# A change to a kernel

A Trainium2 kernel in raw Bass. Each change is traced through the code before it is run; then its result is given, and at the end why.

## The inputs

From the reference program:

~~~python
kernel_name = 'mk_audio_tower_d2_tok_audfeat512_r4_2c2135'
~~~

The reference program's inputs, by name, type and shape:

~~~text
x: float32 [16, 256, 128]
L0_tok_w_compress: float32 [64, 128, 1]
L0_tok_b_compress: float32 [64]
L0_tok_w_main: float32 [64, 64, 3]
L0_tok_b_main: float32 [64]
L0_tok_w_expand: float32 [128, 64, 1]
L0_tok_b_expand: float32 [128]
L0_tok_g_conv_norm: float32 [128]
L0_tok_b_conv_norm: float32 [128]
L0_tok_w_ff1: float32 [64, 128]
L0_tok_b_ff1: float32 [64]
L0_tok_w_ff2: float32 [128, 64]
L0_tok_b_ff2: float32 [128]
L0_tok_g_ff_norm: float32 [128]
L0_tok_b_ff_norm: float32 [128]
L0_attn_mk_w: float32 [128, 128]
L0_attn_mv_w: float32 [128, 128]
L0_attn_ln_g: float32 [128]
L0_attn_ln_b: float32 [128]
L0_attn_in_proj_w: float32 [512, 128]
L0_attn_conv_w: float32 [256, 4]
L0_attn_conv_b: float32 [256]
L0_attn_x_proj_w: float32 [40, 256]
L0_attn_dt_proj_w: float32 [256, 8]
L0_attn_dt_proj_b: float32 [256]
L0_attn_A_log: float32 [256, 16]
L0_attn_D: float32 [256]
L0_attn_out_proj_w: float32 [128, 256]
L0_ffn_router_w: float32 [128, 8]
L0_ffn_router_b: float32 [8]
L0_ffn_gate_up_proj: float32 [8, 128, 512]
L0_ffn_gate_up_proj_bias: float32 [8, 512]
L0_ffn_down_proj: float32 [8, 256, 128]
L0_ffn_down_proj_bias: float32 [8, 128]
L1_attn_ip_w: float32 [128, 128]
L1_attn_ip_b: float32 [128]
L1_attn_fw_ln_g: float32 [2, 128]
L1_attn_fw_ln_b: float32 [2, 128]
L1_attn_fw_slow_w: float32 [2, 1544, 128]
L1_attn_fw_out_w: float32 [2, 128, 512]
L1_attn_ff_ln_g: float32 [128]
L1_attn_ff_ln_b: float32 [128]
L1_attn_ff_w1: float32 [512, 128]
L1_attn_ff_b1: float32 [512]
L1_attn_ff_w2: float32 [128, 512]
L1_attn_ff_b2: float32 [128]
L1_ffn_gate_w: float32 [8, 128]
L1_ffn_w1: float32 [8, 128, 128]
L1_ffn_b1: float32 [8, 128]
L1_ffn_w2: float32 [8, 128, 128]
L1_ffn_b2: float32 [8, 128]
L1_ffn_sw1: float32 [128, 128]
L1_ffn_sb1: float32 [128]
L1_ffn_sw2: float32 [128, 128]
L1_ffn_sb2: float32 [128]
~~~

## The kernel

This version passes the check below. Parts that the changes do not touch are left out, as marked.

~~~python
from contextlib import ExitStack
import numpy as np
import concourse.bass as bass
from concourse import mybir
F32 = mybir.dt.float32
U32 = mybir.dt.uint32
BF16 = mybir.dt.bfloat16
ALU = mybir.AluOpType
ACT = mybir.ActivationFunctionType
AX = mybir.AxisListType.X
B, S, H = 16, 256, 128
L = S - 2
# ... lines 13 to 15 left out
C = L // 2
BN = H // 2
E = 8
# ... lines 19 to 21 left out
DR = 8
NH, D = 8, 64
FF = 512
EPS = 1e-5
LANES = 2
# ... lines 27 to 31 left out
        self.nc, self.ins, self.out = nc, ins, out
# ... lines 33 to 42 left out
        semaphore = self.nc.alloc_semaphore(f"{tag}_loaded")
# ... lines 44 to 49 left out
        for tile, source, semaphore in self.to_load:
# ... lines 51 to 62 left out
def work_out(engine, *counts):
    for count in counts:
        if not isinstance(count, int):
            engine.to_reg(count)
def cols(t, width):
    return bass.ds(t * width, width)
def token_mixer(k):
    nc = k.nc
    N = 2 * S
    with ExitStack() as ctx:
        def sb(name, shape):
            return ctx.enter_context(nc.sbuf_tensor(name, shape, F32))
# ... lines 75 to 83 left out
        x = sb("x_in", [H, B * S])
# ... lines 85 to 89 left out
        scale = [sb(f"scale{u}", [H, N]) for u in lanes]
        normed = [sb(f"normed{u}", [H, N]) for u in lanes]
        second = [sb(f"second{u}", [H, N]) for u in lanes]
# ... lines 93 to 207 left out
def norm_pe(pe, k, ln, i, source, ready, squares, acc, at, var, n=512):
# ... lines 209 to 217 left out
def norm_act(act, k, ln, i, squares, scale, acc, at, var, n=512):
# ... lines 219 to 230 left out
def norm_dve(dve, ln, i, scale, acc, at, out, n=512):
    for u in range(len(out)):
        dve.wait_ge(ln["scale"], i + u + 1)
        dst = out[u] if n != 512 else out[u][:, 0:n]
# ... lines 235 to 247 left out
def block_norm(k):
# ... lines 249 to 251 left out
    with ExitStack() as ctx:
        lanes = range(WIDE)
        squares = [ctx.enter_context(nc.sbuf_tensor(f"{name}_sq{u}", [H, W2], F32)) for u in lanes]
        scale = [ctx.enter_context(nc.sbuf_tensor(f"{name}_scale{u}", [H, W2], F32)) for u in lanes]
# ... lines 256 to 278 left out
def router(k, tag, w, b, loaded, scores):
    nc = k.nc
    NC = T // C
    with ExitStack() as ctx:
        def sb(name, shape, dt=F32):
            return ctx.enter_context(nc.sbuf_tensor(f"{tag}_{name}", shape, dt))
# ... lines 285 to 289 left out
        first, second = sb("first", [C, NC, 1]), sb("second", [C, NC, 1])
# ... lines 291 to 295 left out
        turned = [ctx.enter_context(nc.psum_tensor(f"{tag}_turned{n}", [128, 512], F32)) for n in range(4)]
# ... lines 297 to 317 left out
        def _(act):
# ... lines 319 to 321 left out
            for t in range(NT):
                act.wait_ge(turned_done, t + 1)
                at = slice(t * W2, (t + 1) * W2)
# ... lines 325 to 328 left out
        def _(dve):
# ... lines 330 to 356 left out
            for c in range(NC):
                ins = dve.max(best[:, c, :], logits[:, c, :])
            link(ins)
            for c in range(NC):
                ins = dve.max_index(where[:, c, :], best[:, c, :], logits[:, c, :])
# ... lines 362 to 386 left out
            for at in PARTS:
                link(dve.tensor_copy(parted[:, :, :], whole[:, :, :]))
                ins = dve.tensor_copy(wide[:, :, at:at + E], parted[:, :, :])
# ... lines 390 to 413 left out
def external_attention(k, xm):
    nc = k.nc
    with ExitStack() as ctx:
        def sb(name, shape, dt=F32):
            return ctx.enter_context(nc.sbuf_tensor(f"ea_{name}", shape, dt))
# ... lines 419 to 427 left out
        turned = [sb(f"turned{u}", [128, W2]) for u in lanes]
        squares = [sb(f"squares{u}", [H, W2]) for u in lanes]
        scale = [sb(f"scale{u}", [H, W2]) for u in lanes]
# ... lines 431 to 531 left out
def mamba(k, xm, weights, loaded):
    nc = k.nc
    HV = range(2)
    with ExitStack() as ctx:
        def sb(name, shape, dt=F32):
            return ctx.enter_context(nc.sbuf_tensor(f"ma_{name}", shape, dt))
# ... lines 538 to 547 left out
        rest, dtr = sb("rest", [128, W2]), sb("dtr", [DR, W2])
        soft = [sb(f"soft{h}", [H, W2]) for h in HV]
        da = [[sb(f"da{h}{n}", [H, 2, L + 1]) for n in range(4)] for h in HV]
        state = [sb(f"state{n}", [H, 2, L + 1]) for n in range(4)]
# ... lines 552 to 674 left out
        def _(act):
# ... lines 676 to 678 left out
            for h in HV:
                act.wait_ge(turned_w, h + 1)
                act.activation(w_tap[:, :, h, :], p[h][:, :].rearrange("p (t d) -> p t d", t=4),
                               ACT.Copy).then_inc(taps, 1)
# ... lines 683 to 693 left out
            def keep_rank(t):
                act.wait_ge(s["dtr_sum"], t + 1)
                act.activation(dtr[:, :], p[1][0:DR, 0:W2], ACT.Copy).then_inc(s["dtr"], 1)
            def softplus(t, q):
# ... lines 698 to 702 left out
                for h in HV:
                    act.wait_ge(s["abs"], 2 * t + h + 1)
                    act.activation(soft[h][:, :], soft[h][:, :], ACT.Exp, scale=-1.0)\
                        .then_inc(s["exp"], 1)
                for h in HV:
                    act.wait_ge(s["exp"], 2 * t + h + 1)
# ... lines 709 to 714 left out
            def tile(t, u, before, more):
# ... lines 716 to 720 left out
                for n in range(DS):
                    for h in HV:
                        act.wait_ge(s["scan"], done + 2 * n - 7 + h if n >= 4 else done)
                        act.activation(da[h][n % 4][:, :, 1:L + 1], two(dt[u][h][:, :]), ACT.Exp,
                                       scale=a[:, h, n:n + 1]).then_inc(s["da"], 1)
# ... lines 726 to 752 left out
        def _(dve):
# ... lines 754 to 797 left out
            def add(t):
                dve.wait_ge(s["out"], t + 1)
                dve.tensor_tensor(k.h[:, cols(t, W2)], p[0][:, 0:W2], k.h[:, cols(t, W2)], ALU.add)\
                    .then_inc(s["added"], 1)
# ... lines 802 to 835 left out
def run_experts0(k, weights, loaded):
    nc = k.nc
    with ExitStack() as ctx:
        def sb(name, shape, dt=F32):
            return ctx.enter_context(nc.sbuf_tensor(f"ex0_{name}", shape, dt))
# ... lines 841 to 858 left out
        def _(pe):
            pe.wait_ge(loaded, 64)
            with pe.Fori(0, NT) as t:
# ... lines 862 to 868 left out
                for n, (e, j) in enumerate(halves):
# ... lines 870 to 885 left out
                    if n == 0:
                        pe.wait_ge(s["added"], t)
# ... lines 888 to 893 left out
        def _(act):
            act.wait_ge(ready, 2)
            with act.Fori(0, NT) as t:
                done = t * NHF
                for n, (e, j) in enumerate(halves):
# ... lines 899 to 901 left out
                    act.activation(sig[j][:, :], gate[j][:, 0:W2], ACT.Sigmoid,
                                   bias=gate_scaled[:, e, j:j + 1], scale=1.702).then_inc(s["sig"], 1)
        @block.vector
        def _(dve):
# ... lines 906 to 910 left out
            with dve.Fori(0, NT) as t:
# ... lines 912 to 928 left out
                dve.tensor_tensor(k.h[:, cols(t, W2)], total[:, 0:W2], k.h[:, cols(t, W2)], ALU.add)\
                    .then_inc(s["added"], 1)
# ... lines 931 to 945 left out
def input_projection(k, weights, loaded):
    nc = k.nc
    with ExitStack() as ctx:
        def sb(name, shape, dt=F32):
            return ctx.enter_context(nc.sbuf_tensor(f"ip_{name}", shape, dt))
# ... lines 951 to 955 left out
        scale = [sb(f"scale{u}", [H, W2]) for u in lanes]
        acc = [[ctx.enter_context(nc.psum_tensor(f"ip_p{u}_{n}", [128, 512], F32)) for n in range(2)]
               for u in lanes]
        projected, added, affine = sem("projected"), sem("added"), sem("affine")
# ... lines 960 to 977 left out
        def _(dve):
            dve.wait_ge(loaded, 32)
            with dve.Fori(0, NT // WIDE) as step:
                i = step * WIDE
                xn = [k.xn[:, cols(i + u, W2)] for u in lanes]
                for u in lanes:
                    dve.wait_ge(projected, i + u + 1)
                    dve.tensor_scalar(k.r[:, cols(i + u, W2)], acc[u][0][:, 0:W2], vec[:, 0:1], None,
                                      ALU.add).then_inc(added, 1)
# ... lines 987 to 991 left out
def feed_forward(k, weights, loaded):
    nc = k.nc
    NB = FF // H
    with ExitStack() as ctx:
        def sb(name, shape, dt=F32):
            return ctx.enter_context(nc.sbuf_tensor(f"ff_{name}", shape, dt))
# ... lines 998 to 1002 left out
        scale = [sb(f"scale{u}", [H, W2]) for u in lanes]
# ... lines 1004 to 1007 left out
        s = {n: sem(n) for n in ("affine1", "up", "relu", "down", "added", "affine2")}
# ... lines 1009 to 1014 left out
        def _(pe):
            pe.wait_ge(loaded, 48)
            with pe.Fori(0, NT // WIDE) as step:
# ... lines 1018 to 1021 left out
                for n in range(NB):
                    for u in lanes:
                        if n == 0:
                            pe.wait_ge(s["affine1"], i + u + 1)
                        else:
                            pe.wait_ge(s["relu"], i * NB + (n - 1) * WIDE + u + 1)
                        pe.matmul(acc[u][n % 2][:, 0:W2], w1[:, n, :], normed[u][:, :],
                                  start=True, stop=True).then_inc(s["up"], 1)
                for u in lanes:
                    pe.wait_ge(s["relu"], (i + WIDE) * NB)
# ... lines 1032 to 1038 left out
        def _(act):
            act.wait_ge(loaded, 48)
            with act.Fori(0, NT // WIDE) as step:
                i = step * WIDE
                norm_act(act, k, ln[0], i, squares, scale, acc, 0, 1, W2)
                for n in range(NB):
                    for u in lanes:
                        act.wait_ge(s["up"], i * NB + n * WIDE + u + 1)
# ... lines 1047 to 1050 left out
        def _(dve):
            dve.wait_ge(loaded, 48)
            with dve.Fori(0, NT // WIDE) as step:
# ... lines 1054 to 1060 left out
                for u in lanes:
                    r = k.r[:, cols(i + u, W2)]
                    dve.wait_ge(s["down"], i + u + 1)
                    dve.scalar_tensor_tensor(r, acc[u][0][:, 0:W2], vec[:, 4:5], r, ALU.add, ALU.add)\
                        .then_inc(s["added"], 1)
# ... lines 1066 to 1070 left out
def fast_weights(k, layer, weights, loaded, n_loaded):
    nc = k.nc
    tag = f"fw{layer}"
    NP = NH // 2
    BLOCK = 32
    NB = 128 // BLOCK
    LANES_OF = NB * LANES * NH
    with ExitStack() as ctx:
        def sb(name, shape, dt=F32):
            return ctx.enter_context(nc.sbuf_tensor(f"{tag}_{name}", shape, dt))
# ... lines 1081 to 1088 left out
        both = lambda name, shape: [per(f"{name}{parity}_", shape) for parity in range(2)]
        top = {n: per("top_" + n, [C, NH, 1]) for n in "kq"}
        total = {n: per("total_" + n, [C, NH, 1]) for n in "kq"}
        q_rows = per("q_rows", [128, NH, D])
        beta = sb("beta", [C, LANES, NH, 1])
        kb_scale = per("kb_scale", [C, NH, 1])
        kb = per("kb", [128, NH, D])
        k_t = per("k_t", [128, NP, 128])
        lane_a = sb("lane_a", [2 * LANES_OF, BLOCK, BLOCK])
        lane_x = sb("lane_x", [2 * LANES_OF, BLOCK // 2, BLOCK])
        lane_p = sb("lane_p", [2 * LANES_OF, BLOCK // 2, BLOCK])
        k_rows = both("k_rows", [128, NH, D])
        rhs = both("rhs", [128, NH, D])
        kb_t = both("kb_t", [128, NP, 128])
# ... lines 1103 to 1108 stand in the diff
        out_t = sb("out_t", [128, NP, L])
        bank = ctx.enter_context(nc.psum_tensor(f"{tag}_p", [128, 8, 512], F32))
        a_dram = nc.dram_tensor(f"{tag}_a_dram", (NB, LANES * NH, BLOCK, BLOCK), F32).ap()
        x_dram = nc.dram_tensor(f"{tag}_x_dram", (NB, LANES * NH, BLOCK, BLOCK), F32).ap()
        heads = lambda ap: ap.rearrange("p (h d) -> p h d", h=NH)
# ... lines 1114 to 1120 stand in the diff
        cleared = sem("cleared")
        s = {n: sem(n) for n in (
            "copied", "proj_k", "proj_q", "proj_v", "proj_beta", "top_k", "top_q", "shift_k", "shift_q",
            "exp_k", "exp_q", "total_k", "total_q", "recip_k", "recip_q", "rows_k", "rows_q",
# ... lines 1125 to 1133 stand in the diff
        def stages(eng, stage):
            stage(0, 0, True, False, False)
            stage(1, 1, True, True, False)
            with eng.Fori(0, (B - 2) // 2) as step:
                first = step * 2
                stage(first + 2, 0, True, True, True)
                stage(first + 3, 1, True, True, True)
            stage(B, B % 2, False, True, True)
            stage(B + 1, (B + 1) % 2, False, False, True)
        @block.sync
        def _(sp):
            lanes_of = lambda f: slice(f * LANES_OF, (f + 1) * LANES_OF)
            def stage(b, par, prepares, substitutes, finishes):
                if substitutes:
                    x_written, solved_before = b * 32, b * 2 - 2
                    work_out(sp, b, x_written, solved_before)
                    sp.wait_ge(inverted[-1], b)
                    for f in range(2):
# ... lines 1152 to 1161 stand in the diff
                    sp.wait_ge(s["a_t"], chunks_ready)
                    for g in range(NB):
                        sp.dma_start(a_dram[g].rearrange("n j i -> j n i"),
                                     a_t[par][rows_of(g), :, :, :, rows_of(g)].rearrange("j u r p i -> j (u r p) i"))\
                            .then_inc(s["a_out"], 16)
                    sp.wait_ge(s["a_out"], a_written)
                    for f in range(2):
                        sp.dma_start(lane_a[lanes_of(f)], a_dram.rearrange("g n j i -> (g n) j i"))\
                            .then_inc(s["a_in"], 16)
            stages(sp, stage)
            sp.wait_ge(s["x_in"], B * 16 * NB)
        @block.gpsimd
        def _(pool):
            for u in chunks:
                for t in (k_rows[0][u], k_rows[1][u], q_rows[u], kb[u], rhs[0][u], rhs[1][u]):
                    pool.memset(t[:, :, :], 0.0)
            pool.memset(x_t[:, :, :, :, :], 0.0).then_inc(cleared, 1)
            pool.wait_ge(cleared, 1)
            pool.wait_ge(loaded, n_loaded)
            pool.tensor_copy(xs[:, :], k.xn[:, cols(0, L)]).then_inc(s["copied"], 1)
            wide = lambda ap: ap.to_broadcast([C, NH, D])
            def stage(b, par, prepares, substitutes, finishes):
# ... lines 1184 to 1186 left out
                for u in chunks:
                    pool.wait_ge(s["kb_scale"], c + u + 1)
                    pool.tensor_tensor(kb[u][0:C], k_rows[par][u][0:C], wide(kb_scale[u][:, :, :]), ALU.mult)\
# ... lines 1190 to 1192 left out
                for u in chunks:
                    pool.wait_ge(s["recip_q"], c + u + 1)
                    pool.tensor_tensor(q_rows[u][0:C], q_rows[u][0:C], wide(total["q"][u][:, :, :]), ALU.mult)\
                        .then_inc(s["rows_q"], 1)
# ... lines 1197 to 1202 left out
                pool.tensor_copy(xs[:, :], k.xn[:, cols((b + 1) % B, L)]).then_inc(s["copied"], 1)
                for u in chunks:
                    pool.wait_ge(s["qk_copied"], c + u + 1)
                    pool.tensor_tensor(qk[par][u][:, 1], qk[par][u][:, 1],
                                       lower.to_broadcast([128, NP, 128]), ALU.mult).then_inc(s["qk_odd"], 1)
            stages(pool, stage)
        @block.tensor
        def _(pe):
            pe.wait_ge(loaded, n_loaded)
            pe.wait_ge(cleared, 1)
            def settle():
                pe.wait_ge(loaded, n_loaded)
            def stage(b, par, prepares, substitutes, finishes):
                c = b * 2
                done = par ^ 1
                middle = (substitutes, done, (c - 1, c))
                final = (finishes, par, (c - 3, c - 2))
                if substitutes:
                    x_ready, batches_before = b * (16 * NB), b - 1
                    work_out(pe, b, *middle[2], x_ready, batches_before)
                if finishes:
                    work_out(pe, *final[2])
                def project(name, u, bk, free, count):
                    if not prepares:
                        return
                    at, n = {"k": (NH * D, NH * D), "q": (0, NH * D), "v": (2 * NH * D, NH * D),
                             "beta": (3 * NH * D, NH)}[name]
                    if name == "k":
                        pe.wait_ge(s["copied"], b + 1)
                    pe.wait_ge(s[free], count)
                    pe.matmul(bank[0:C, bk, u * NH:u * NH + n] if name == "beta" else bank[0:C, bk, 0:n],
                              xs[:, u * C:(u + 1) * C], w[:, at:at + n],
                              start=True, stop=True).then_inc(s["proj_" + name], 1)
                def turn(name, u, src, bk, ready, free, count):
                    if not prepares:
                        return
                    pe.wait_ge(s[free], count)
                    pe.wait_ge(s[ready], c + u + 1)
                    for p in range(NP):
                        mm = pe.transpose(bank[:, bk, p * 128:(p + 1) * 128], src[:, 2 * p:2 * p + 2, :], k.ident)
                    mm.then_inc(s["turn_" + name], 1)
                def sum_a(u):
# ... lines 1245 to 1249 left out
                    pe.wait_ge(s["kb_t"], c + (1 if u == 0 else 2))
                    for p in range(NP):
                        for r in range(2):
                            mm = pe.matmul(bank[:, SUM_A[u] + r, p * 128:(p + 1) * 128], k_t[u][half(r), p, :],
                                           kb_t[par][u][half(r), p, :], start=True, stop=True)
                    mm.then_inc(s["a_sum"], 1)
                def sum_qk(u, part):
                    if not prepares:
                        return
                    if part == 0:
                        settle()
                        if u == 0:
                            pe.wait_ge(s["a_t"], c + 2)
                        else:
                            pe.wait_ge(s["rhs"], c + 2)
                        pe.wait_ge(s["q_t"], c + u + 1)
                    for p in (2 * part, 2 * part + 1):
                        for r in range(2):
                            mm = pe.matmul(bank[:, SUM_QK[u][r], p * 128:(p + 1) * 128], k_t[u][half(r), p, :],
# ... lines 1269 to 1309 stand in the diff
                                       u_new[0][:, h, :], start=True, stop=True)
                    mm.then_inc(s["state_sum"], 1)
                def carry():
                    if not substitutes:
                        return
                    settle()
# ... lines 1316 to 1322 stand in the diff
                    if not substitutes:
                        return
                    if start == 0:
# ... lines 1326 to 1332 stand in the diff
                                       qk[done][0][:, r, p, :], start=True, stop=True)
                    if stop == NH:
                        mm.then_inc(s["out_sum"], 1)
                def second_outputs():
# ... lines 1337 to 1352 stand in the diff
                        return
                    pe.wait_ge(s["out_t"], final[2][1])
                    for p in range(NP):
                        mm = pe.matmul(bank[:, PROJECT, 0:L], w_out[:, p, :], out_t[:, p, :],
# ... lines 1357 to 1402 stand in the diff
            load_exp_ln(act)
            def stage(b, par, prepares, substitutes, finishes):
                c = b * 2
                def exp(name, u, rows):
                    if prepares:
                        act.wait_ge(s["shift_" + name], c + u + 1)
                        act.activation(rows[0:C], rows[0:C], ACT.Exp).then_inc(s["exp_" + name], 1)
                def turned(name, u, bk, dst):
                    if prepares:
                        act.wait_ge(s["turn_" + name], c + u + 1)
                        act.activation(dst[:, :, :], pairs(bank[:, bk, :]), ACT.Copy).then_inc(s[name + "_t"], 1)
                def copy_a(u):
                    if prepares:
                        act.wait_ge(s["a_sum"], c + u + 1)
                        act.activation(a_t[par][:, u].rearrange("j r p i -> j r (p i)"),
                                       bank[:, SUM_A[u]:SUM_A[u] + 2, :], ACT.Copy).then_inc(s["a_t"], 1)
                def copy_qk(u):
                    if prepares:
# ... lines 1421 to 1432 stand in the diff
                    act.activation(out_t[:, :, u * C:(u + 1) * C], pairs(bank[:, OUT, :])[:, :, 0:C],
# ... lines 1434 to 1473 stand in the diff
            dve.wait_ge(loaded, n_loaded)
            dve.wait_ge(cleared, 1)
            wide = lambda ap: ap.to_broadcast([C, NH, D])
            def stage(b, par, prepares, substitutes, finishes):
                c = b * 2
                done = par ^ 1
                bank_of = {"k": PROJ_K, "q": PROJ_Q}
                rows = {"k": k_rows[par], "q": q_rows}
                def maximum(n, u):
                    if prepares:
                        dve.wait_ge(s["proj_" + n], c + u + 1)
                        dve.tensor_reduce(top[n][u][:, :, :], heads(bank[0:C, bank_of[n][u], :]), AX, ALU.max)\
                            .then_inc(s["top_" + n], 1)
                def shift(n, u):
                    if prepares:
                        dve.wait_ge(s["top_" + n], c + u + 1)
                        dve.tensor_tensor(rows[n][u][0:C], heads(bank[0:C, bank_of[n][u], :]),
                                          wide(top[n][u][:, :, :]), ALU.subtract).then_inc(s["shift_" + n], 1)
# ... lines 1492 to 1500 left out
                def scale_kb(u):
                    if prepares:
                        dve.wait_ge(s["beta"], b + 1)
                        dve.wait_ge(s["recip_k"], c + u + 1)
                        dve.tensor_tensor(kb_scale[u][:, :, :], total["k"][u][:, :, :], beta[:, u], ALU.mult)\
                            .then_inc(s["kb_scale"], 1)
                def right_hand_side(u):
                    if prepares:
                        dve.wait_ge(s["proj_v"], c + u + 1)
                        dve.tensor_tensor(rhs[par][u][0:C], heads(bank[0:C, PROJ_V[u], :]), wide(beta[:, u]), ALU.mult)\
# ... lines 1511 to 1523 stand in the diff
                        dve.tensor_tensor(qk[par][u][:, 0], pairs(bank[:, SUM_QK[u][0], :]),
                                          lower.to_broadcast([128, NP, 128]), ALU.mult).then_inc(s["qk_even"], 1)
                def invert(batch, start, stop):
                    for j in range(start, stop):
                        shape = [2 * LANES_OF, j // 2 + 1, BLOCK - 1 - j]
                        if j == 0:
                            dve.wait_ge(s["a_in"], batch * 32 + 32)
                            dve.wait_ge(s["unit"], batch + 1)
                        else:
                            dve.wait_ge(inverted[j - 1], batch + 1)
                        below = lane_x[:, 0:shape[1], j + 1:BLOCK]
                        p = lane_p[:, 0:shape[1], 0:shape[2]]
                        dve.tensor_tensor(p, lane_a[:, j:j + 1, j + 1:BLOCK].to_broadcast(shape),
                                          lane_x[:, 0:shape[1], j:j + 1].to_broadcast(shape), ALU.mult)\
                            .then_inc(product[j], 1)
                        dve.wait_ge(product[j], batch + 1)
                        dve.tensor_tensor(below, below, p, ALU.subtract).then_inc(inverted[j], 1)
                def begin(start, stop):
                    if prepares:
                        invert(b, start, stop)
                def go_on(start, stop):
                    if substitutes:
# ... lines 1546 to 1555 stand in the diff
                        .then_inc(s["beta_one"], 1)
                sums("k", 0)
                if prepares:
# ... lines 1559 to 1605 stand in the diff
                dve.tensor_tensor(k.h[:, :], k.h[:, :], k.r[:, :], ALU.add)
MASK_COLS = 128 + 16 * 32
def delta_masks():
    m = np.zeros((128, MASK_COLS), np.float32)
    m[:, 0:128] = np.arange(128)[:, None] <= np.arange(128)[None, :]
    for odd in range(2):
# ... lines 1612 to 1622 left out
def run_experts1(k, weights, loaded):
    nc = k.nc
    with ExitStack() as ctx:
        def sb(name, shape, dt=F32):
            return ctx.enter_context(nc.sbuf_tensor(f"ex1_{name}", shape, dt))
# ... lines 1628 to 1640 left out
        def _(pe):
            pe.wait_ge(loaded, 16 * 6)
            with pe.Fori(0, NT) as t:
                done = t * E
                x = k.xn[:, cols(t, W2)]
                def second(e):
# ... lines 1647 to 1652 left out
                for e in range(E):
# ... lines 1654 to 1662 left out
                    if e == 0:
                        pe.wait_ge(s["added"], t)
# ... lines 1665 to 1687 left out
        def _(dve):
            dve.wait_ge(loaded, 16 * 6)
            with dve.Fori(0, NT) as t:
# ... lines 1691 to 1699 left out
                dve.scalar_tensor_tensor(k.h[:, cols(t, W2)], total[:, 0:W2], vec[:, E + 1:E + 2],
                                         k.h[:, cols(t, W2)], ALU.add, ALU.add).then_inc(s["added"], 1)
def store(k):
    nc = k.nc
    with ExitStack() as ctx:
# ... lines 1705 to 1707 left out
        def _(sp):
            sp.dma_start(k.out, k.h[:, :]).then_inc(stored, 16)
            sp.wait_ge(stored, 16)
PHASES = [setup, token_mixer, attention0, experts0, attention1, experts1, store]
def build(nc, ins, out, phases=None):
# ... lines 1713 to 1735 left out
        for part in PARTS:
# ... lines 1737 to 1767 left out
    for at in PARTS:
# ... lines 1769 to 1800 left out
def kernel(**inputs):
# ... lines 1802 to 1805 left out
    ins = {n: nc.dram_tensor(f"in_{n}", a.shape, mybir.dt.from_np(a.dtype), kind="ExternalInput").ap()
# ... lines 1807 to 1811 left out
~~~

## The check

Each version is built for the chip and then run in the instruction-level simulator with its race detector on. The run must end, and the outputs must be finite and agree with the reference within bounds. A version can fail by a data race, a semaphore race, a deadlock, NaN or inf, wrong values, a read of memory that it has not written, or a refusal by the build. The simulator fills memory that was never written with NaN and refuses most reads of bytes that still belong to an earlier tile.

## Change 1, to the kernel above

~~~diff
--- before.py
+++ after.py
@@ -1103,6 +1103,9 @@
         q_t = both("q_t", [128, NP, 128])
         qk = both("qk", [128, 2, NP, 128])
         a_t = [sb(f"a_t{parity}", [128, LANES, 2, NP, 128]) for parity in range(2)]
+        x_rows = sb("x_rows", [128, LANES * NH, BLOCK])
+        x_turned = sb("x_turned", [128, LANES * NH, BLOCK])
+        below = sb("below", [128, LANES * NH, BLOCK])
         x_t = sb("x_t", [128, LANES, 2, NP, 128])
         u_new = per("u_new", [128, NH, D])
         state = sb("state", [128, NP, D])
@@ -1114,7 +1117,10 @@
         pairs = lambda ap: ap.rearrange("p (n c) -> p n c", n=NP)
         half = lambda r: slice(64 * r, 64 * r + 64)
         rows_of = lambda g: slice(BLOCK * g, BLOCK * g + BLOCK)
-        SOLVE, JOIN, OUT, PROJECT = 0, 1, 2, 1
+        block_of = lambda t, g, i: t[rows_of(g), :, :, :, rows_of(i)].rearrange("c u r p i -> c (u r p) i")
+        blocks = lambda ap: ap.rearrange("p (n i) -> p n i", n=LANES * NH)
+        SOLVE, REST, OUT, PROJECT = 0, 1, 2, 1
+        BELOW, CORNER = 2, 1
         PROJ_K, PROJ_Q, PROJ_V, BETA = (4, 5), (7, 3), (4, 5), 6
         TURN_K, TURN_KB, TURN_Q = (4, 5), (6, 7), (3, 6)
         SUM_A, SUM_QK = (4, 6), ((7, 3), (4, 5))
@@ -1125,9 +1131,10 @@
             "beta_exp", "beta_one", "beta", "kb", "rhs", "turn_k", "turn_q", "turn_kb", "k_t", "q_t",
             "kb_t", "a_sum", "a_t", "qk_sum", "qk_even", "qk_copied", "qk_odd",
             "a_out", "a_in", "unit", "kb_scale", "x_out", "x_in",
-            *(f"solve_sum{g}" for g in range(NB)), *(f"solved{g}" for g in range(NB)),
-            *(f"join_sum{g}" for g in range(1, NB)), *(f"joined{g}" for g in range(1, NB)),
+            "x_rows", "x_turned", "below_sum", "below", "corner_sum", "corner_upper", "corner_lower",
+            "first_sum", "first", "rest_sum", "rest", "second_sum", "second",
             "state_sum", "state", "carried_sum", "carried", "out_sum", "out_t", "projected", "added")}
+        SPLIT = 20
         product = [sem(f"product{j}") for j in range(BLOCK - 1)]
         inverted = [sem(f"inverted{j}") for j in range(BLOCK - 1)]
         block = ctx.enter_context(nc.Block())
@@ -1152,10 +1159,13 @@
                         sp.dma_start(x_dram.rearrange("g n (c f) i -> f (g n) c i", f=2)[f],
                                      lane_x[lanes_of(f)]).then_inc(s["x_out"], 16)
                     sp.wait_ge(s["x_out"], x_written)
-                    sp.wait_ge(s[f"solve_sum{NB - 1}"], solved_before)
                     for g in range(NB):
-                        sp.dma_start(x_t[rows_of(g), :, :, :, rows_of(g)].rearrange("c u r p i -> c (u r p) i"),
-                                     x_dram[g].rearrange("n c i -> c n i")).then_inc(s["x_in"], 16)
+                        sp.dma_start(x_rows[rows_of(g)], x_dram[g].rearrange("n c i -> c n i"))\
+                            .then_inc(s["x_rows"], 16)
+                    sp.wait_ge(s["second_sum"], solved_before)
+                    for g in range(NB):
+                        sp.dma_start(block_of(x_t, g, g), x_dram[g].rearrange("n c i -> c n i"))\
+                            .then_inc(s["x_in"], 16)
                 if prepares:
                     chunks_ready, a_written = b * 2 + 2, b * (16 * NB) + 16 * NB
                     work_out(sp, chunks_ready, a_written)
@@ -1269,41 +1279,75 @@
                                            q_t[par][u][half(r), p, :], start=True, stop=True)
                     if part == 1:
                         mm.then_inc(s["qk_sum"], 1)
-                def solve(batch, u, g):
+                def below_blocks():
+                    if not substitutes:
+                        return
+                    settle()
+                    pe.wait_ge(s["x_turned"], b)
+                    pe.wait_ge(s["out_t"], c - 2)
+                    for n in range(LANES * NH):
+                        u, r, p = n // NH, n // NP % 2, n % NP
+                        for g in (0, 2):
+                            mm = pe.matmul(bank[rows_of(g + 1), BELOW, n * BLOCK:(n + 1) * BLOCK],
+                                           a_t[done][rows_of(g), u, r, p, rows_of(g + 1)], x_turned[rows_of(g), n, :],
+                                           start=True, stop=True, tile_position=(BLOCK * g, BLOCK * (g + 1)))
+                    mm.then_inc(s["below_sum"], 1)
+                def corner_blocks():
+                    if not substitutes:
+                        return
+                    settle()
+                    pe.wait_ge(s["below"], b)
+                    pe.wait_ge(s["x_in"], x_ready)
+                    pe.wait_ge(s["added"], batches_before)
+                    for n in range(LANES * NH):
+                        u, r, p = n // NH, n // NP % 2, n % NP
+                        for g in (0, 2):
+                            mm = pe.matmul(bank[rows_of(g), CORNER, n * BLOCK:(n + 1) * BLOCK],
+                                           below[rows_of(g + 1), n, :], x_t[rows_of(g + 1), u, r, p, rows_of(g + 1)],
+                                           start=True, stop=True, tile_position=(BLOCK * (g + 1), BLOCK * g))
+                    mm.then_inc(s["corner_sum"], 1)
+                def solve_first(batch, u):
                     wanted, parity, upto = batch
                     if not wanted:
                         return
                     settle()
-                    if u == 0 and g == 0:
-                        pe.wait_ge(s["x_in"], x_ready)
+                    if u == 0:
+                        pe.wait_ge(s["corner_upper"], b)
                         pe.wait_ge(s["rhs"], c)
-                        pe.wait_ge(s["added"], batches_before)
-                    elif g == 0:
-                        pe.wait_ge(s["carried"], b)
                     else:
-                        pe.wait_ge(s[f"joined{g}"], upto[u])
+                        pe.wait_ge(s["carried"], b - 1)
                     for h in range(NH):
-                        mm = pe.matmul(bank[rows_of(g), SOLVE, h * D:(h + 1) * D],
-                                       x_t[:, u, h % 2, h // 2, rows_of(g)], rhs[parity][u][:, h, :],
-                                       start=True, stop=True, tile_position=(0, BLOCK * g))
-                    mm.then_inc(s[f"solve_sum{g}"], 1)
-                def join(batch, u, g):
+                        mm = pe.matmul(bank[half(0), SOLVE, h * D:(h + 1) * D], x_t[:, u, h % 2, h // 2, half(0)],
+                                       rhs[parity][u][:, h, :], start=True, stop=True, tile_position=(0, 0))
+                    mm.then_inc(s["first_sum"], 1)
+                def join_rest(batch, u):
                     wanted, parity, upto = batch
                     if not wanted:
                         return
                     settle()
-                    pe.wait_ge(s[f"solved{g - 1}"], upto[u])
-                    above = slice(0, BLOCK * g)
+                    pe.wait_ge(s["first"], upto[u])
+                    if u == 0:
+                        pe.wait_ge(s["corner_lower"], b)
                     for h in range(NH):
-                        mm = pe.matmul(bank[rows_of(g), JOIN, h * D:(h + 1) * D],
-                                       a_t[parity][above, u, h % 2, h // 2, rows_of(g)], u_new[u][above, h, :],
-                                       start=True, stop=True, tile_position=(0, BLOCK * g))
-                    mm.then_inc(s[f"join_sum{g}"], 1)
+                        mm = pe.matmul(bank[half(1), REST, h * D:(h + 1) * D],
+                                       a_t[parity][half(0), u, h % 2, h // 2, half(1)], u_new[u][half(0), h, :],
+                                       start=True, stop=True, tile_position=(0, 64))
+                    mm.then_inc(s["rest_sum"], 1)
+                def solve_second(batch, u):
+                    wanted, parity, upto = batch
+                    if not wanted:
+                        return
+                    settle()
+                    pe.wait_ge(s["rest"], upto[u])
+                    for h in range(NH):
+                        mm = pe.matmul(bank[half(1), SOLVE, h * D:(h + 1) * D], x_t[:, u, h % 2, h // 2, half(1)],
+                                       rhs[parity][u][:, h, :], start=True, stop=True, tile_position=(0, 64))
+                    mm.then_inc(s["second_sum"], 1)
                 def next_state():
                     if not substitutes:
                         return
                     settle()
-                    pe.wait_ge(s[f"solved{NB - 1}"], middle[2][0])
+                    pe.wait_ge(s["second"], middle[2][0])
                     for h in range(NH):
                         p, r = divmod(h, 2)
                         mm = pe.matmul(bank[half(r), SOLVE, p * D:(p + 1) * D], k_rows[done][0][:, h, :],
@@ -1316,7 +1360,7 @@
                     pe.wait_ge(s["state"], b)
                     for p in range(NP):
                         for r in range(2):
-                            mm = pe.matmul(bank[:, (SOLVE, JOIN)[r], p * D:(p + 1) * D], kb_t[done][1][half(r), p, :],
+                            mm = pe.matmul(bank[:, (SOLVE, REST)[r], p * D:(p + 1) * D], kb_t[done][1][half(r), p, :],
                                            state[half(r), p, :], start=True, stop=True)
                     mm.then_inc(s["carried_sum"], 1)
                 def first_outputs(start, stop):
@@ -1326,7 +1370,7 @@
                         settle()
                         pe.wait_ge(s["qk_even"], middle[2][0])
                         pe.wait_ge(s["qk_odd"], middle[2][0])
-                        pe.wait_ge(s["out_t"], c - 2)
+                        pe.wait_ge(s["below"], b)
                     for h in range(start, stop):
                         p, r = divmod(h, 2)
                         mm = pe.matmul(bank[half(r), OUT, p * 128:(p + 1) * 128], u_new[0][:, h, :],
@@ -1337,16 +1381,19 @@
                     if not finishes:
                         return
                     settle()
+                    pe.wait_ge(s["out_t"], final[2][0])
+                    dst = lambda p, r: bank[half(r), OUT, p * 128:(p + 1) * 128]
+                    for p in range(NP):
+                        for r in range(2):
+                            pe.matmul(dst(p, r), state[half(r), p, :], q_t[par][1][half(r), p, :],
+                                      start=p == 0, stop=False, skip_group_check=True)
                     pe.wait_ge(s["qk_even"], final[2][1])
                     pe.wait_ge(s["qk_odd"], final[2][1])
-                    pe.wait_ge(s[f"solved{NB - 1}"], final[2][1])
-                    pe.wait_ge(s["out_t"], final[2][0])
-                    for h in range(NH):
-                        p, r = divmod(h, 2)
-                        dst = bank[half(r), OUT, p * 128:(p + 1) * 128]
-                        pe.matmul(dst, u_new[1][:, h, :], qk[par][1][:, r, p, :], start=True, stop=False)
-                        mm = pe.matmul(dst, state[half(r), p, :], q_t[par][1][half(r), p, :],
-                                       start=False, stop=True)
+                    pe.wait_ge(s["second"], final[2][1])
+                    for p in range(NP):
+                        for r in range(2):
+                            mm = pe.matmul(dst(p, r), u_new[1][:, 2 * p + r, :], qk[par][1][:, r, p, :],
+                                           start=False, stop=p == NP - 1, skip_group_check=True)
                     mm.then_inc(s["out_sum"], 1)
                 def project_out():
                     if not finishes:
@@ -1357,46 +1404,38 @@
                                        start=p == 0, stop=p == NP - 1)
                     mm.then_inc(s["projected"], 1)
                 project("k", 0, PROJ_K[0], "qk_even", c)
-                solve(final, 1, 2)
+                solve_first(final, 1)
                 project("k", 1, PROJ_K[1], "qk_copied", c)
-                join(final, 1, 3)
+                join_rest(final, 1)
                 project("beta", 0, BETA, "q_t", c)
                 project("beta", 1, BETA, "q_t", c)
                 project("q", 0, PROJ_Q[0], "qk_even", c)
-                solve(final, 1, 3)
+                solve_second(final, 1)
                 project("q", 1, PROJ_Q[1], "qk_copied", c)
                 second_outputs()
-                project_out()
                 turn("kb", 0, kb[0], TURN_KB[0], "kb", "beta_exp", b + 1)
                 turn("k", 0, k_rows[par][0], TURN_K[0], "rows_k", "shift_k", c + 1)
+                project_out()
                 turn("kb", 1, kb[1], TURN_KB[1], "kb", "shift_q", c + 1)
                 turn("k", 1, k_rows[par][1], TURN_K[1], "rows_k", "shift_k", c + 2)
                 sum_a(0)
                 sum_a(1)
-                solve(middle, 0, 0)
                 turn("q", 0, q_rows[0], TURN_Q[0], "rows_q", "shift_q", c + 2)
-                join(middle, 0, 1)
+                turn("q", 1, q_rows[1], TURN_Q[1], "rows_q", "a_t", c + 2)
+                below_blocks()
                 project("v", 0, PROJ_V[0], "a_t", c + 1)
-                solve(middle, 0, 1)
+                corner_blocks()
                 project("v", 1, PROJ_V[1], "a_t", c + 1)
-                join(middle, 0, 2)
-                turn("q", 1, q_rows[1], TURN_Q[1], "rows_q", "a_t", c + 2)
-                solve(middle, 0, 2)
+                solve_first(middle, 0)
                 sum_qk(0, 0)
-                join(middle, 0, 3)
                 sum_qk(0, 1)
-                solve(middle, 0, 3)
+                join_rest(middle, 0)
                 sum_qk(1, 0)
+                solve_second(middle, 0)
+                sum_qk(1, 1)
                 next_state()
-                first_outputs(0, NH // 4)
+                first_outputs(0, NH)
                 carry()
-                first_outputs(NH // 4, NH // 2)
-                solve(middle, 1, 0)
-                first_outputs(NH // 2, NH)
-                join(middle, 1, 1)
-                sum_qk(1, 1)
-                solve(middle, 1, 1)
-                join(middle, 1, 2)
             stages(pe, stage)
         @block.scalar
         def _(act):
@@ -1421,12 +1460,18 @@
                         act.wait_ge(s["qk_sum"], c + u + 1)
                         act.activation(qk[par][u][:, 1], pairs(bank[:, SUM_QK[u][1], :]), ACT.Copy)\
                             .then_inc(s["qk_copied"], 1)
-                def solved(batch, u, g):
+                def solved(batch, u, part):
                     wanted, upto = batch
                     if wanted:
-                        act.wait_ge(s[f"solve_sum{g}"], upto[u])
-                        act.activation(u_new[u][rows_of(g)], heads(bank[rows_of(g), SOLVE, :]), ACT.Copy)\
-                            .then_inc(s[f"solved{g}"], 1)
+                        name = ("first", "second")[part]
+                        act.wait_ge(s[name + "_sum"], upto[u])
+                        act.activation(u_new[u][half(part)], heads(bank[half(part), SOLVE, :]), ACT.Copy)\
+                            .then_inc(s[name], 1)
+                def corner(g, name):
+                    if substitutes:
+                        act.wait_ge(s["corner_sum"], b)
+                        act.activation(block_of(x_t, g, g + 1), blocks(bank[rows_of(g), CORNER, :]), ACT.Copy)\
+                            .then_inc(s[name], 1)
                 def outputs(u, batches):
                     act.wait_ge(s["out_sum"], batches * 2 + u + 1)
                     act.wait_ge(s["projected"], batches)
@@ -1434,40 +1479,43 @@
                                    ACT.Copy).then_inc(s["out_t"], 1)
                 middle = (substitutes, (c - 1, c))
                 final = (finishes, (c - 3, c - 2))
-                solved(final, 1, 2)
+                solved(final, 1, 0)
                 if prepares:
                     act.wait_ge(s["proj_beta"], c + 2)
                     act.activation(beta[:, :, :, 0], bank[0:C, BETA, 0:LANES * NH].rearrange("p (u h) -> p u h", u=LANES),
                                    ACT.Exp, scale=-1.0).then_inc(s["beta_exp"], 1)
                 exp("k", 0, k_rows[par][0])
-                solved(final, 1, 3)
+                solved(final, 1, 1)
                 exp("k", 1, k_rows[par][1])
+                exp("q", 0, q_rows[0])
+                exp("q", 1, q_rows[1])
                 if finishes:
                     outputs(1, b - 2)
-                exp("q", 0, q_rows[0])
-                exp("q", 1, q_rows[1])
                 turned("kb", 0, TURN_KB[0], kb_t[par][0])
                 turned("k", 0, TURN_K[0], k_t[0])
                 turned("kb", 1, TURN_KB[1], kb_t[par][1])
                 turned("k", 1, TURN_K[1], k_t[1])
                 copy_a(0)
                 copy_a(1)
+                turned("q", 0, TURN_Q[0], q_t[par][0])
+                turned("q", 1, TURN_Q[1], q_t[par][1])
+                if substitutes:
+                    act.wait_ge(s["below_sum"], b)
+                    for g in (0, 2):
+                        ins = act.activation(below[rows_of(g + 1)], blocks(bank[rows_of(g + 1), BELOW, :]), ACT.Copy,
+                                             scale=-1.0)
+                    ins.then_inc(s["below"], 1)
+                corner(0, "corner_upper")
+                corner(2, "corner_lower")
                 solved(middle, 0, 0)
-                turned("q", 0, TURN_Q[0], q_t[par][0])
+                copy_qk(0)
                 solved(middle, 0, 1)
-                turned("q", 1, TURN_Q[1], q_t[par][1])
-                solved(middle, 0, 2)
-                copy_qk(0)
-                solved(middle, 0, 3)
+                copy_qk(1)
                 if substitutes:
                     act.wait_ge(s["state_sum"], b)
                     act.activation(state[:, :, :], bank[:, SOLVE, 0:NP * D].rearrange("p (n d) -> p n d", n=NP),
                                    ACT.Copy).then_inc(s["state"], 1)
-                solved(middle, 1, 0)
-                if substitutes:
                     outputs(0, b - 1)
-                solved(middle, 1, 1)
-                copy_qk(1)
             stages(act, stage)
         @block.vector
         def _(dve):
@@ -1511,13 +1559,20 @@
                             .then_inc(s["rhs"], 1)
                 middle = (substitutes, done, (c - 1, c))
                 final = (finishes, par, (c - 3, c - 2))
-                def joined(batch, u, g):
+                def rest(batch, u):
                     wanted, parity, upto = batch
                     if wanted:
-                        at = rhs[parity][u][rows_of(g)]
-                        dve.wait_ge(s[f"join_sum{g}"], upto[u])
-                        dve.tensor_tensor(at, at, heads(bank[rows_of(g), JOIN, :]), ALU.subtract)\
-                            .then_inc(s[f"joined{g}"], 1)
+                        at = rhs[parity][u][half(1)]
+                        dve.wait_ge(s["rest_sum"], upto[u])
+                        dve.tensor_tensor(at, at, heads(bank[half(1), REST, :]), ALU.subtract)\
+                            .then_inc(s["rest"], 1)
+                def turn_blocks():
+                    if substitutes:
+                        x_rows_ready = b * (16 * NB)
+                        work_out(dve, x_rows_ready)
+                        dve.wait_ge(s["x_rows"], x_rows_ready)
+                        dve.transpose(x_turned[:, :, :].rearrange("p n i -> p (n i)"),
+                                      x_rows[:, :, :].rearrange("p n i -> p (n i)")).then_inc(s["x_turned"], 1)
                 def mask_qk(u):
                     if prepares:
                         dve.wait_ge(s["qk_sum"], c + u + 1)
@@ -1546,10 +1601,9 @@
                         invert(b - 1, start, stop)
                 maximum("k", 0)
                 shift("k", 0)
-                joined(final, 1, 3)
                 maximum("k", 1)
+                rest(final, 1)
                 shift("k", 1)
-                go_on(25, 26)
                 if prepares:
                     dve.wait_ge(s["beta_exp"], b + 1)
                     dve.tensor_scalar(beta[:, :, :, :], beta[:, :, :, :], 1.0, None, ALU.add)\
@@ -1559,47 +1613,40 @@
                     dve.wait_ge(s["beta_one"], b + 1)
                     dve.reciprocal(beta[:, :, :, :], beta[:, :, :, :]).then_inc(s["beta"], 1)
                 inverse_sums("k", 0)
+                scale_kb(0)
+                maximum("q", 0)
+                shift("q", 0)
                 sums("k", 1)
-                scale_kb(0)
                 inverse_sums("k", 1)
-                go_on(26, 27)
                 scale_kb(1)
-                maximum("q", 0)
-                go_on(27, 28)
-                shift("q", 0)
                 maximum("q", 1)
-                go_on(28, 29)
                 shift("q", 1)
-                go_on(29, BLOCK - 1)
                 sums("q", 0)
                 sums("q", 1)
                 inverse_sums("q", 0)
                 inverse_sums("q", 1)
+                go_on(SPLIT, BLOCK - 1)
                 if finishes:
                     r_at = k.r[:, cols(b - 2, L)]
                     dve.wait_ge(s["projected"], b - 1)
                     dve.tensor_tensor(r_at, bank[:, PROJECT, 0:L], r_at, ALU.add).then_inc(s["added"], 1)
-                joined(middle, 0, 1)
+                begin(0, 6)
+                turn_blocks()
+                begin(6, 9)
                 right_hand_side(0)
-                joined(middle, 0, 2)
+                begin(9, 11)
                 right_hand_side(1)
-                begin(0, 2)
-                begin(2, 6)
-                joined(middle, 0, 3)
+                begin(11, 13)
                 mask_qk(0)
-                begin(6, 16)
+                rest(middle, 0)
+                begin(13, 16)
+                mask_qk(1)
+                begin(16, SPLIT)
                 if substitutes:
                     v = rhs[done][1][:, :, :].rearrange("p (n r) d -> p r n d", r=2)
                     dve.wait_ge(s["carried_sum"], b)
                     dve.tensor_tensor(v, v, bank[:, 0:2, 0:NP * D].rearrange("p r (n d) -> p r n d", n=NP),
                                       ALU.subtract).then_inc(s["carried"], 1)
-                begin(16, 18)
-                joined(middle, 1, 1)
-                begin(18, 21)
-                mask_qk(1)
-                begin(21, 23)
-                joined(middle, 1, 2)
-                begin(23, 25)
             stages(dve, stage)
             if layer == 1:
                 dve.wait_ge(s["added"], B)
~~~

### Trace

1. The diff, in order.
   - SBUF: adds `x_rows`, `x_turned` and `below`, each [128, 16, 32].
   - Names: JOIN becomes REST (bank 1), BELOW is bank 2, CORNER is bank 1. Fourteen semaphores go and thirteen come.
   - Sync: new `x_rows` loads. The x_t loads now wait on `second_sum`.
   - PE: `below_blocks`, `corner_blocks`, `solve_first`, `join_rest`, `solve_second`. `second_outputs` is reordered with new start flags, and the issue order changes.
   - ACT: half-sized `solved`, a negated copy into `below`, corner copies into x_t, new order.
   - DVE: `rest`, `turn_blocks`, inversion split at 20, new order.

2. Is the algebra right? With X = T^T on the diagonal, x_t[0,1] must be -X00 · At01 · X11.
   - `below_blocks` gives a_t[0,1]^T · x_turned. The VectorE transpose works on independent 32×32 blocks, so x_turned holds X00^T for each n.
   - The `scale=-1.0` copy gives below = -At01^T X00^T. `corner_blocks` gives below^T · X11, the wanted product.
   - n = 13 gives u=1, r=1, p=1. `block_of` flattens (u r p) as 8u+4r+p = 13, which agrees.
   - Blocks (0,1) and (2,3) are filled; the rest of x_t stays zero from the pool memset. A 64-row half is then solved whole, and `join_rest` brings in a_t[0:64, 64:128].

3. Operands. `below` uses tiles (0,32) and (64,96); `corner` uses (32,0) and (96,64). Each equals its SBUF start row and PSUM start partition. Sixteen blocks of 32 fp32 fill 2 KiB, one bank. The two row tiles write different quadrants, where the Trainium skill's PSUM page reports collisions only within one bank × quadrant. `join_rest` is K=64 at (0,64); `solve_second` is K=128 at (0,64). All fit.

4. First writes of the new buffers. Four `x_rows` DMAs cover all 128 rows, +64 a stage, and DVE waits for `b * (16 * NB)`: 64 at b=1, 512 at b=8, 1024 at b=16. `x_turned` is written whole. Only rows 32-63 and 96-127 of `below` are written, and only those are read. No unwritten byte is read.

5. Could the next batch overwrite x_rows, x_dram or x_t too early?
   - SP at stage b waits `inverted[-1] >= b`, issued by DVE after stage b-1's `turn_blocks` and `rest`. `rest` follows `rest_sum`, which follows PE's `x_in` wait. So all x_dram readers are done.
   - x_t: the wait is `second_sum >= 2b-2`. Final solves at stage b bring it to 2(b-1): 0 at b=1, 14 at b=8, 30 at b=16. Both chunks of the old batch have been read.
   - ACT's corner writes follow `corner_sum`, behind the final solves on PE.

6. Bank 2. `below_blocks` waits `out_t >= c-2`: stage b's `outputs(1, b-2)` makes that count 2b-2. `first_outputs` dropped this wait, but has `s["below"] >= b`, set after ACT read the bank, and PE itself already passed the old wait. `second_outputs` next stage waits c-3, which includes `outputs(0, ...)`. Closed in every stage.

7. Bank 1. `project_out` follows out_t, itself after `second`, after `rest`. `corner_blocks` waits `added >= b-1`, reached by stage b's add (b=2: 1; b=16: 15). `join_rest(middle)` waits `corner_lower >= b`, and the upper copy is earlier on ACT. `carry` waits `state`, after `second`, after `rest`. Next, `solve_first(final)` waits `carried >= b-1`, covering DVE's read of banks 0 and 1.

8. Bank 0. `solve_first(middle)` waits `corner_upper`, later on ACT than `solved(final, 1, 1)`. `solve_second` waits `rest`, which follows `first`. `next_state` waits `second >= 2b-1`. The removed joined/solved waits all have successors.

9. Does `start=p==0` lose partial sums? The p=0 matmul for r=0 clears bank 2 in quadrants 0-1, and r=1 clears 2-3. p=1..3 with start=False find clear bits and overwrite; by the Trainium skill's PSUM page the zero region is the whole bank over the written quadrants. The later u_new matmuls find set bits and add. No start lies between, so the sum is whole. `state` and q_t[par][1] are already ordered: `out_t >= c-3` follows ACT's state copy, and PE waited for q_t in an earlier `sum_qk`.

10. Can the new order deadlock?
   - Top of stage: PE k0, solve_first, k1, join_rest (needs ACT first), then solve_second (needs DVE rest, placed after maximum k1). ACT starts with that first copy. No cycle.
   - `turn kb0` needs pool kb, which needs `scale_kb(0)`, not project_out. `outputs(1)` on ACT needs only earlier PE work and exp q.
   - DVE `begin(0, 6)` needs a_in, so copy_a, whose sum_a PE reaches before below_blocks; then `turn_blocks` needs x_rows, issued before a_out on SP.
   - `right_hand_side(1)` needs v1, behind corner_blocks; that needs below, x_in and the add, all earlier on their queues. ACT's q turns precede below, as on PE.
   - mask 0, rest, mask 1 on DVE match sum_qk(0), join_rest, sum_qk(1,1); ACT takes second before copy_qk(1), as PE does.
   - Pool's `unit` lines are left out; DVE waits directly on no visible pool work between stage start and `go_on(20, 31)`.

11. Inversion ranges: begin covers 0-6-9-11-13-16-20, go_on 20-31, each j once, chained by `inverted[j-1]`. Boundary stage 17 runs only final: carried 16, first 32, second 32 all exist. x_ready is used only under `substitutes`.

12. Remaining writes: a_t[done] in below_blocks has the opposite parity to copy_a; a_t[par] in final is read before sum_a. rhs[par] is rewritten only after proj_v, behind solve_second(final) on PE. q_rows is rewritten by shift q after earlier turns, proven by DVE's mask wait. Bank 6 for turn q1 waits `a_t c+2`. All hold. SBUF grows by 6 KiB a partition; the total cannot be formed from the printed lines.

13. Forecast: no fault found. The riskiest new access is the corner product sharing bank 1 with PROJECT, closed by `pe.wait_ge(s["added"], batches_before)` and `corner_lower`. Residual doubt sits with builder limits and left-out lines. A pass is expected.

Verdict before the run: it passes the check (chance of passing: 83 in 100).

### Result

The version passed the check. It also gave the right result on a Trainium2 chip.

## Why change 1 passed

A near version failed with a semaphore race:

~~~text
SemaphoreRace: DVE (I-9884) waits for semaphore $146 fw0_x_in >= 1984, which can be met by SP (I-7474) (incremented it to 1936), SP (I-7475) (incremented it to 1952), SP (I-7476) (incremented it to 1968), SP (I-7477) (incremented it to 1984) and also by SP (I-7479) (incremented it to 2000), SP (I-7480) (incremented it to 2016), SP (I-7481) (incremented it to 2032), SP (I-7482) (incremented it to 2048): on hardware the wait may pass after either.
~~~

From that version to this one:

~~~diff
--- before.py
+++ after.py
@@ -1132,5 +1132,5 @@
             "kb_t", "a_sum", "a_t", "qk_sum", "qk_even", "qk_copied", "qk_odd",
             "a_out", "a_in", "unit", "kb_scale", "x_out", "x_in",
-            "x_turned", "below_sum", "below", "corner_sum", "corner_upper", "corner_lower",
+            "x_rows", "x_turned", "below_sum", "below", "corner_sum", "corner_upper", "corner_lower",
             "first_sum", "first", "rest_sum", "rest", "second_sum", "second",
             "state_sum", "state", "carried_sum", "carried", "out_sum", "out_t", "projected", "added")}
@@ -1162,5 +1162,5 @@
                     for g in range(NB):
                         sp.dma_start(x_rows[rows_of(g)], x_dram[g].rearrange("n c i -> c n i"))\
-                            .then_inc(s["x_in"], 16)
+                            .then_inc(s["x_rows"], 16)
                     sp.wait_ge(s["second_sum"], solved_before)
                     for g in range(NB):
@@ -1180,5 +1180,5 @@
                             .then_inc(s["a_in"], 16)
             stages(sp, stage)
-            sp.wait_ge(s["x_in"], B * 32 * NB)
+            sp.wait_ge(s["x_in"], B * 16 * NB)
         @block.gpsimd
         def _(pool):
@@ -1229,5 +1229,5 @@
                 final = (finishes, par, (c - 3, c - 2))
                 if substitutes:
-                    x_ready, batches_before = b * (32 * NB), b - 1
+                    x_ready, batches_before = b * (16 * NB), b - 1
                     work_out(pe, b, *middle[2], x_ready, batches_before)
                 if finishes:
@@ -1569,7 +1569,7 @@
                 def turn_blocks():
                     if substitutes:
-                        x_rows_ready = b * (32 * NB) - 16 * NB
+                        x_rows_ready = b * (16 * NB)
                         work_out(dve, x_rows_ready)
-                        dve.wait_ge(s["x_in"], x_rows_ready)
+                        dve.wait_ge(s["x_rows"], x_rows_ready)
                         dve.transpose(x_turned[:, :, :].rearrange("p n i -> p (n i)"),
                                       x_rows[:, :, :].rearrange("p n i -> p (n i)")).then_inc(s["x_turned"], 1)
~~~

The fragile place is where SP issues two groups of four DMAs per batch: first into `x_rows`, then into `x_t`. DVE's `turn_blocks` needs only the first group. What keeps it right is that `x_rows` has its own semaphore: `.then_inc(s["x_rows"], 16)`, met by `dve.wait_ge(s["x_rows"], x_rows_ready)` with `x_rows_ready = b * (16 * NB)`.

The near version counted both groups on `x_in` and waited for `b * (32 * NB) - 16 * NB`. At b=16 that is 1984, the value in the message. The batch starts from 1920. Its first four increments, I-7474 to I-7477, give 1936 to 1984; I-7479 to I-7482 give 2000 to 2048. Between the groups SP waits only for `second_sum`, which says nothing about the first group having landed. An `x_t` completion could therefore fill the count while an `x_rows` block is missing.

The rule is in the message and on the Trainium skill's DMA page: DMAs finish independently, and two in flight on one semaphore can satisfy a wait early.

Now the wait needs all four increments of its batch. SP issues the next batch's loads only after `inverted[-1]` reaches the next count, which DVE signals after `turn_blocks`, so no later increment can meet the wait.

The trace in hindsight. The forecast was right. Steps 4 and 5 decided it: `x_rows` gains 64 a stage (64, 512, 1024), and SP's `inverted[-1]` wait keeps the next loads behind `turn_blocks`. The trace used this against overwriting and never asked whether another DMA's increment could meet DVE's wait.

Step 3 is false in "reports collisions only within one bank × quadrant": the PSUM page also quotes AWS that different row tiles cannot access the same bank at the same time. The measured error there is for one bank × quadrant. This version's right result on the chip shows no harm from it in that run.

Step 10's pool remark rested on left-out lines, and step 12 could not form the SBUF total; the pass settles both for this build.

To carry over. When a change adds a second group of DMAs beside one already counted, check that a wait for one group cannot be met by the other's increments: give each group its own semaphore, wait for the full count of everything in flight on it, or order the other group's increments after the wait or after the increments that the wait counts.
